# A change to a kernel

A Trainium2 kernel in raw Bass. Each change is traced through the code before it is run; then its result is given, and at the end why.

## The inputs

From the reference program:

~~~python
kernel_name = 'mk_adaln_d1_jaxref_r4_17a8f1'
_drawn_inputs = setup_inputs
def setup_inputs(seed: int=0):
    np.random.seed(seed)
    _w = jnp.asarray
    def _L0_attn_setup():
        import jax, jax.numpy as jnp
        import numpy as np
        B, S, D_MODEL, D_K = (4, 512, 256, 1)
        D_QKV = D_MODEL * D_K
        MASK_NEG = -9000000000000000.0
        def _scaled_dot_product_attention(q, k, v):
            d_k = k.shape[-1]
            scores = jnp.einsum('bqd,bkd->bqk', q, k) / jnp.sqrt(jnp.float32(d_k))
            scores = jnp.triu(scores, k=0)
            scores = jnp.where(scores == 0, MASK_NEG, scores)
            attn = jax.nn.softmax(scores, axis=-1)
            return jnp.einsum('bqk,bkd->bqd', attn, v)
        key = jax.random.key(seed)
        kx, kw = jax.random.split(key)
        x = jax.random.normal(kx, (B, S, D_MODEL), dtype=jnp.float32)
        W = jax.random.normal(kw, (D_MODEL, 3 * D_QKV), dtype=jnp.float32) * (1.0 / np.sqrt(D_MODEL))
        return {'x': x, 'W': W}
    _L0_attn_in = _L0_attn_setup()
    def _L0_ffn_setup():
        import jax, jax.numpy as jnp
        import numpy as np
        TOP_K = 2
        key = jax.random.key(seed)
        k1, k2, k3, k4, k5 = jax.random.split(key, 5)
        B, S, D, F, E = (2, 256, 256, 512, 8)
        return {'x': jax.random.normal(k1, (B, S, D), dtype=jnp.float32), 'router_kernel_DE': jax.random.normal(k2, (D, E), dtype=jnp.float32) * 0.02, 'kernel_gating_EDF': jax.random.normal(k3, (E, D, F), dtype=jnp.float32) * 0.02, 'kernel_up_EDF': jax.random.normal(k4, (E, D, F), dtype=jnp.float32) * 0.02, 'kernel_down_EFD': jax.random.normal(k5, (E, F, D), dtype=jnp.float32) * 0.02}
    _L0_ffn_in = _L0_ffn_setup()
    _L0_c = _w((lambda *s: np.random.randn(*s).astype(np.float32) * 0.05)(4, 256))
    _L0_wmod = _w((lambda *s: np.random.randn(*s).astype(np.float32) * 0.05)(256, 6 * 256) * 256 ** (-0.5))
    _d = {'L0_attn_x': _L0_attn_in['x'], 'L0_attn_W': _L0_attn_in['W'], 'L0_ffn_router_kernel_DE': _L0_ffn_in['router_kernel_DE'], 'L0_ffn_kernel_gating_EDF': _L0_ffn_in['kernel_gating_EDF'], 'L0_ffn_kernel_up_EDF': _L0_ffn_in['kernel_up_EDF'], 'L0_ffn_kernel_down_EFD': _L0_ffn_in['kernel_down_EFD'], 'L0_c': _L0_c, 'L0_wmod': _L0_wmod}
    _x0 = _d['L0_attn_x']
    _d['L0_attn_x'] = jax.random.normal(jax.random.fold_in(jax.random.key(seed), 1), (4, 1024, 256), dtype=_x0.dtype)
    del _x0
    return _d
def setup_inputs(seed=0):
    import zlib
    import numpy as np
    out = dict(_drawn_inputs(seed))
    spreads = {}
    factors = {'L0_ffn_router_kernel_DE': 8.0,
     'L0_ffn_kernel_gating_EDF': 8.0,
     'L0_ffn_kernel_up_EDF': 8.0,
     'L0_ffn_kernel_down_EFD': 8.0}
    for name, (base, spread) in spreads.items():
        noise = np.random.default_rng([zlib.crc32(name.encode()), seed]).standard_normal(out[name].shape)
        drawn = base * np.exp(spread * noise) if base else spread * noise
        out[name] = jnp.asarray(drawn.astype(out[name].dtype))
    for name, factor in factors.items():
        out[name] = (out[name] * factor).astype(out[name].dtype)
    return out
~~~

## The kernel

This version passes the check below. Parts that the changes do not touch are left out, as marked.

~~~python
from contextlib import ExitStack
import concourse.bass as bass
from concourse import mybir
fp32 = mybir.dt.float32
bf16 = mybir.dt.bfloat16
i32 = mybir.dt.int32
ALU = mybir.AluOpType
ACT = mybir.ActivationFunctionType
AX = mybir.AxisListType
P = 128
B, S, D = 4, 1024, 256
E, F = 8, 512
DC, FC = D // P, F // P
NT = S // P
# ... lines 15 to 17 left out
MASK_NEG = -9000000000000000.0
LOWEST = -3.4028234663852886e38
# ... lines 20 to 27 left out
ORDER = [0, 7, 1, 6, 2, 5, 3, 4]
# ... lines 29 to 35 left out
class Uses:
    def __init__(self, first, later, end, buffers):
        self.first, self.later, self.end, self.n = first, later, end, buffers
# ... lines 39 to 47 left out
    def buf(self, it, use):
        return self.at(it, use)[0]
    def full(self, it, use):
        _, k, rounds = self.at(it, use)
        return rounds + (k + 1)
# ... lines 53 to 68 left out
TP_MAIN, MISC_MAIN = main_uses()
TPU = Uses([("v", 0), ("v", 1), ("v", 2), ("v", 3)] + TP_MAIN,
           [("h", 4), ("h", 5), ("v", 0), ("v", 1), ("h", 6), ("v", 2), ("v", 3), ("h", 7)] + TP_MAIN,
           [("h", n) for n in range(4, 8)], 2)
MISCU = Uses(["vsum"] + [u for u in MISC_MAIN if u != "rank"],
# ... lines 74 to 79 stand in the diff
    ctx = ExitStack()
    with ctx:
        def sb(name, shape, dt=fp32):
            return ctx.enter_context(nc.sbuf_tensor(name, shape, dt))
        def pb(name, shape):
            return ctx.enter_context(nc.psum_tensor(name, shape, fp32))
        def sem(name):
            return ctx.enter_context(nc.semaphore(name))
# ... lines 88 to 96 left out
        before = sb("before", [P, P], bf16)
        ones = sb("ones", [P, P], bf16)
# ... lines 99 to 102 left out
        choice_rank = sb("choice_rank", [P, E])
        int_tmp = sb("int_tmp", [P, P], i32)
# ... lines 105 to 110 stand in the diff
        mod_now = sb("mod_now", [P, 2 * DC])
        silu_c = sb("silu_c", [P, DC, B])
# ... lines 113 to 117 left out
        pen = sb("pen", [P, S])
# ... lines 119 to 121 left out
        xr = sb("xr", [P, 4, D])
        x1 = sb("x1", [P, 2, D])
        h2 = sb("h2", [P, NT, D])
        h2_rows = sb("h2_rows", [P, NT, ROW])
        h2T = sb("h2T", [P, 2, D])
        hsum = sb("hsum", [P, DC, NT])
        vsum = sb("vsum", [NT, D])
# ... lines 129 to 133 left out
        stats2 = sb("stats2", [P, 6])
        mv2 = sb("mv2", [P, 2, 2])
# ... lines 136 to 142 stand in the diff
        pm_rows = sb("pm_rows", [P, NT, NT])
        pmT = sb("pmT", [NT, 2, P])
# ... lines 145 to 147 left out
        pick = sb("pick", [P, 2, NT, E])
        slot = sb("slot", [P, NT])
# ... lines 150 to 156 stand in the diff
        pad_at = sb("pad_at", [1, E])
        steps32 = sb("steps32", [P, NTT])
# ... lines 159 to 178 left out
        po = pb("po", [P, 512])
        pmisc = pb("pmisc", [P, 512])
        attn_in, router_in, cond_in, wmod_in = sem("attn_in"), sem("router_in"), sem("cond_in"), sem("wmod_in")
        expert_in, pads_out, mod_out, mod_in = sem("expert_in"), sem("pads_out"), sem("mod_out"), sem("mod_in")
        consts_made, pool_done, dve_done = sem("consts_made"), sem("pool_done"), sem("dve_done")
        pool_passed = sem("pool_passed")
        setup_pe, setup_dve, setup_act = sem("setup_pe"), sem("setup_dve"), sem("setup_act")
        x_in, xr_in = sem("x_in"), [sem(f"xr_in{n}") for n in range(4)]
        veps_made, rstd_made, shift_made, xn_made = sem("veps_made"), sem("rstd_made"), sem("shift_made"), sem("xn_made")
# ... lines 188 to 202 stand in the diff
        hin_in = [sem(f"hin_in{n}") for n in range(UN)]
        hTp_full, hinT_made = sem("hTp_full"), sem("hinT_made")
        gu_full, act_made, fused_made = sem("gu_full"), sem("act_made"), sem("fused_made")
        fTp_full, fusedT_made, y_full, y_made = sem("fTp_full"), sem("fusedT_made"), sem("y_full"), sem("y_made")
        extra_made = sem("extra_made")
        y_out = [sem(f"y_out{n}") for n in range(UN)]
        gb_in = [sem(f"gb_in{n}") for n in range(UN)]
        out_done = sem("out_done")
# ... lines 211 to 216 left out
        def _(sp):
            sp.dma_start(cond_sb, cond[:, :]).then_inc(cond_in, 16)
            sp.dma_start(xb[:, :, :], x[0, :, :].rearrange("(t p) d -> p t d", p=P)).then_inc(x_in, 16)
            sp.dma_start(attn_sb[:, :, :], attn_w.rearrange("(c p) n -> p c n", p=P)).then_inc(attn_in, 16)
            sp.dma_start(wmod_sb, w_mod.rearrange("(c p) n -> p c n", p=P)).then_inc(wmod_in, 16)
            sp.dma_start(router_sb[:, :, :], router.rearrange("(c p) n -> p c n", p=P)).then_inc(router_in, 16)
            sp.wait_ge(setup_dve, 4)
            sp.dma_start(mod_hbm[:, :], mod_flat[:, 0:3, :].rearrange("b j d -> b (j d)")).then_inc(mod_out, 16)
            sp.dma_start(gb_hbm[:, :], mod_flat[:, 3, :]).then_inc(mod_out, 16)
            sp.wait_ge(mod_out, 32)
            sp.dma_start(mod_rows[:, :, :, :].rearrange("p b j d -> p (b j d)"),
                         mod_hbm.rearrange("b n -> (b n)").unsqueeze(0).to_broadcast([P, B * 3 * D])).then_inc(mod_in, 16)
            sp.wait_ge(consts_made, 2)
            sp.dma_start(rows_hbm[DUMMY:DUMMY + P, :], pad_row[:, :]).then_inc(pads_out, 16)
            sp.dma_start(sum_hbm[TOK:TOK + P, :], pad_row[:, 0:D]).then_inc(pads_out, 16)
            def batch(b, first, last):
                if not last:
                    for n in range(2):
                        sp.wait_ge(sc_full[n], nth(b, SC_USES, 1))
                    sp.dma_start(xb[:, :, :], x[bass.ds(b + 1, 1), :, :].rearrange("a (t p) d -> p (a t) d", p=P)
# ... lines 237 to 248 stand in the diff
                    for e in range(E):
                        for dst, src in ((gate_sb, w_gate), (up_sb, w_up), (down_sb, w_down)):
                            sp.dma_start(dst[:, e, :, :], src[e].rearrange("(c p) n -> p c n", p=P)).then_inc(expert_in, 16)
            batch(0, True, False)
            with sp.Fori(1, B - 1) as b:
                batch(b, False, False)
            batch(B - 1, False, True)
            sp.wait_ge(table_made, 2)
            for e in range(E):
                at = sp.value_load(pad_i[0:1, e:e + 1], min_val=0, max_val=E * REG)
                sp.dma_start(rows_hbm[bass.ds(at, P), :], pad_row[:, :]).then_inc(padded, 16)
            sp.wait_ge(padded, 16 * E)
            sp.wait_ge(scattered, 16 * 2 * NTT)
            sp.wait_ge(pads_out, 32)
            def load_rows(t, n):
                at = sp.value_load(tile_row_i[0:1, bass.ds(t, 1)], min_val=0, max_val=DUMMY)
                sp.dma_start(hin[:, n, :], rows_hbm[bass.ds(at, P), :]).then_inc(hin_in[n], 16)
# ... lines 266 to 281 left out
        def _(pool):
            done = [0]
            def link(ins):
                done[0] += 1
                ins.then_inc(pool_done, 1)
                pool.wait_ge(pool_done, done[0])
            def passed():
                pool.sem_inc(pool_passed, 1)
# ... lines 290 to 299 left out
            link(pool.affine_select(out=before[:, :], in_=before[:, :], compare_op=ALU.is_ge, fill=0.0, base=-1,
                                    pattern=[[1, P]], channel_multiplier=-1))
# ... lines 302 to 308 stand in the diff
            link(pool.memset(pad_row[:, :], 0.0))
            for dst, pattern, n, base, per_row in (
# ... lines 311 to 317 left out
                link(pool.tensor_copy(dst, int_tmp[:, 0:n]))
            link(pool.iota(int_tmp[0:1, 0:TILES], pattern=[[1, TILES]], base=0, channel_multiplier=0))
# ... lines 320 to 327 stand in the diff
                        pool.wait_ge(h2_rows_made, nth(b, 1, 0))
                        passed()
# ... lines 330 to 332 left out
                    passed()
                    link(pool.tensor_copy(h2_rows[:, :, D:D + 3], extra[:, c, :, :]))
                for t in tiles:
                    pool.indirect_dma_start(
                        out=rows_hbm[:, :], out_offset=bass.IndirectOffsetOnAxis(ap=slot_i[:, c, t:t + 1], axis=0),
                        in_=h2_rows[:, t, :], in_offset=None).then_inc(scattered, 16)
                if c == 1 and NT - 1 in tiles:
                    pool.wait_ge(scattered, b * (16 * 2 * NT) + 16 * 2 * NT)
                    passed()
                    pool.sem_inc(rows_sent, 1)
            def inverse_deviation(b, pos):
# ... lines 344 to 372 stand in the diff
            batch(B - 1, False, True)
            pool.sem_clear(pool_done)
            done[0] = 0
            end_of(B - 1)
            for c in range(2):
                send_rows(B - 1, c, range(NT))
            def take_extra(t, n, arrived):
# ... lines 380 to 385 left out
                pool.indirect_dma_start(
                    out=gb_rows[:, n, :], out_offset=None, in_=gb_hbm[:, :],
                    in_offset=bass.IndirectOffsetOnAxis(ap=place_i[:, n, 1:2], axis=0)).then_inc(gb_in[n], 16)
# ... lines 389 to 416 left out
        def _(act):
# ... lines 418 to 420 left out
            def normalise(b, tiles):
                act.wait_ge(shift_made, nth(b, 1, 0))
                for t in tiles:
                    act.activation(xb[:, t, :], xb[:, t, :], ACT.Identity, bias=shift[:, t:t + 1],
                                   scale=rstd[:, t:t + 1]).then_inc(xn_made, 1)
# ... lines 426 to 435 left out
            def normalise_x1(b, pos):
                act.wait_ge(shift2_made, nth(b, NT, pos))
                act.activation(h2[:, ORDER[pos], :], x1[:, pos % 2, :], ACT.Identity,
                               bias=shift2[:, pos % 2:pos % 2 + 1], scale=rstd2[:, pos % 2:pos % 2 + 1]
# ... lines 440 to 444 left out
            def batch(b, first, last):
                act.wait_ge(mod_now_made, nth(b, 1, 0))
                for half in range(2):
                    act.wait_ge(sc_full[0], nth(b, SC_USES, half))
                    act.activation(hT[:, 0, half * HALF:(half + 1) * HALF], sc[0][:, half * HALF:(half + 1) * HALF],
                                   ACT.Identity, bias=mod_now[:, 0:1], scale=mod_now[:, DC:DC + 1]
                                   ).then_inc(sc_free[0], 1)
# ... lines 452 to 454 left out
                act.wait_ge(sc_full[0], nth(b, SC_USES, 2))
                act.copy(qT[:, 0, :], sc[0][:, :]).then_inc(sc_free[0], 1)
# ... lines 457 to 459 left out
                def v_out(i):
                    n = TPU.buf(b, ("v", i))
                    act.wait_ge(tp_full[n], TPU.full(b, ("v", i)))
                    act.copy(v_sb[:, 2 * i:2 * i + 2, :].rearrange("p t d -> p (t d)"), tp[n][:, :]
                             ).then_inc(tp_free[n], 1)
                def exponentials(pos):
                    qi = ORDER[pos]
# ... lines 467 to 473 stand in the diff
                v_out(0)
                v_out(1)
                if not first:
# ... lines 477 to 480 left out
                if not first:
                    h2T_out(b - 1, b, 7)
                for k in range(NT):
                    for g, n in groups_of(k):
# ... lines 485 to 490 stand in the diff
                        copy_rows(b - 1)
                    if k >= 2:
# ... lines 493 to 495 left out
                    if k in (1, 3) and not first:
# ... lines 497 to 528 left out
        def _(dve):
            done = [0]
            def link(ins):
                done[0] += 1
                ins.then_inc(dve_done, 1)
                dve.wait_ge(dve_done, done[0])
# ... lines 535 to 541 stand in the diff
                dve.wait_ge(x_in, b * 16 + 16)
                for t in tiles:
# ... lines 544 to 550 left out
                dve.tensor_scalar(veps[:, :], mv[:, :, 1], EPS, None, ALU.add).then_inc(veps_made, 1)
            def ln_shift(b):
                dve.wait_ge(rstd_made, nth(b, 1, 0))
                dve.scalar_tensor_tensor(out=shift[:, :], in0=mv[:, :, 0], scalar=-1.0, in1=rstd[:, :],
                                         op0=ALU.mult, op1=ALU.mult).then_inc(shift_made, 1)
            ln_stats(0, range(NT))
            ln_shift(0)
            dve.wait_ge(setup_pe, 2)
# ... lines 559 to 565 stand in the diff
            link(dve.tensor_copy(cols, pmisc[:, 0:2 * DC * B]))
            n = DC * B
            dve.tensor_scalar(cols[:, n:2 * n], cols[:, n:2 * n], 1.0, None, ALU.add).then_inc(setup_dve, 1)
            dve.wait_ge(setup_dve, 3)
# ... lines 570 to 573 left out
            sign, size = (pen[0:B, n * 2 * D:(n + 1) * 2 * D].rearrange("p (j d) -> p j d", j=2) for n in range(2))
            link(dve.tensor_scalar(sign, gates, 0.0, 2.0, ALU.is_ge, ALU.mult))
            link(dve.tensor_scalar(sign, sign, 1.0, None, ALU.subtract))
            link(dve.tensor_scalar(size, gates, -1.0, None, ALU.mult))
            link(dve.tensor_tensor(size, gates, size, ALU.max))
# ... lines 579 to 585 stand in the diff
            def mask(b, pos):
                qi = ORDER[pos]
                w = (NT - qi) * P
                buf = sc[pos % 2]
                dve.wait_ge(sc_full[pos % 2], nth(b, SC_USES, 3 + pos // 2))
                if pos >= 2:
# ... lines 592 to 604 stand in the diff
                if qi > 0:
                    dve.wait_ge(pm_made, nth(b, NT - 1, sum(1 for q in ORDER[:k] if q > 0)))
                    link(dve.scalar_tensor_tensor(out=rowsum[:, k:k + 1], in0=pm_rows[:, k, 0:1],
# ... lines 608 to 628 stand in the diff
                                  ).then_inc(veps2_made, 1)
            def shift_of(b, pos):
                dve.wait_ge(rstd2_made, nth(b, NT, pos))
# ... lines 632 to 642 stand in the diff
            def batch(b, first, last):
                done[0] = 0
                dve.sem_clear(dve_done)
                dve.tensor_copy(mod_now[:, :], mod_cols[:, :, bass.ds(b, 1)].rearrange("p j a -> p (j a)")
                                ).then_inc(mod_now_made, 1)
                dve.wait_ge(mod_now_made, nth(b, 1, 0))
                for half in range(2):
                    dve.wait_ge(sc_full[1], nth(b, SC_USES, half))
                    dve.tensor_scalar(hT[:, 1, half * HALF:(half + 1) * HALF], sc[1][:, half * HALF:(half + 1) * HALF],
                                      mod_now[:, DC + 1:DC + 2], mod_now[:, 1:2], ALU.mult, ALU.add
                                      ).then_inc(sc_free[1], 1)
# ... lines 654 to 676 stand in the diff
                dve.wait_ge(misc_full, MISCU.full(b, "vsum"))
                dve.tensor_copy(vsum[:, :], pmisc[0:NT, 0:D]).then_inc(misc_free, 1)
                dve.wait_ge(misc_free, MISCU.read(b, "vsum"))
                normaliser(b, 0)
                if not first:
                    logits_out(b, 7)
                    route_logits(b - 1, b)
                for k in range(1, NT):
                    if k + 1 < NT:
                        mask(b, k + 1)
                    if k >= NT - OWN_LG:
                        logits_out(b, k - (NT - OWN_LG))
                    if k == 4 and not first:
                        route_slots(b - 1, b)
                    if k >= 2:
# ... lines 692 to 700 stand in the diff
                        ln_stats(b + 1, range(k // 2 * NT // 2, (k // 2 + 1) * NT // 2))
                    if k == 5 and not last:
# ... lines 703 to 705 left out
            rank3 = choice_rank[:, :].unsqueeze(1).to_broadcast([P, NT, E])
# ... lines 707 to 709 left out
            def route_logits(b, it):
                dve.wait_ge(misc_free, MISCU.read(it, ("lg", NT - 1)))
                link(dve.tensor_reduce(s0, lg[:, :, :], AX.X, ALU.max))
                dve.tensor_tensor(p3, lg[:, :, :], wide(s0), ALU.subtract).then_inc(routed_exp, 1)
            def route_choice(b, c):
# ... lines 715 to 719 left out
                top, one_hot = (s0, s1)[c], pick[:, c, :, :]
                link(dve.tensor_reduce(top, p3, AX.X, ALU.max))
                link(dve.tensor_tensor(t3, p3, wide(top), ALU.is_equal))
                link(dve.tensor_tensor(t3, t3, rank3, ALU.mult))
                link(dve.tensor_reduce(s3, t3, AX.X, ALU.max))
                link(dve.tensor_tensor(one_hot, t3, wide(s3), ALU.is_equal))
# ... lines 726 to 737 stand in the diff
                for c in range(2):
                    counted(dve.tensor_copy(extra[:, c, :, 1:3], token_of[:, bass.ds(b * NT, NT), :]))
                dve.wait_ge(misc_full, MISCU.full(it, "rank"))
                dve.tensor_tensor(t3, pmisc[:, 0:NT * E].rearrange("p (t e) -> p t e", e=E), region3, ALU.add
                                  ).then_inc(misc_free, 1)
# ... lines 743 to 746 left out
                counted(dve.tensor_tensor(extra[:, 1, :, 0], s2, s0, ALU.mult))
                dve.wait_ge(misc_free, MISCU.read(it, "rank"))
                for c in range(2):
                    link(dve.tensor_tensor(q3, t3, pick[:, c, :, :], ALU.mult))
                    link(dve.tensor_reduce(slot[:, :], q3, AX.X, ALU.add))
                    ins = dve.tensor_copy(slot_i[:, c, :], slot[:, :])
# ... lines 753 to 759 stand in the diff
            batch(B - 1, False, True)
            dve.sem_clear(dve_done)
# ... lines 762 to 773 stand in the diff
            for c in range(2):
                route_choice(B - 1, c)
            route_slots(B - 1, B)
            dve.wait_ge(misc_full, MISCU.full(B, "rank") + 1)
            link(dve.tensor_copy(count[:, :], pmisc[:, 0:E]))
# ... lines 779 to 836 left out
        def _(pe):
            pe.wait_ge(consts_made, 1)
            pe.wait_ge(cond_in, 16)
            for c in range(DC):
                mm = pe.transpose(pmisc[:, c * B:(c + 1) * B], cond_sb[:, c * P:(c + 1) * P], ident[0:B, 0:B])
            mm.then_inc(setup_pe, 1)
            pe.wait_ge(attn_in, 16)
            for j in range(2):
                for f in range(DC):
                    for c in range(DC):
                        o = (j * DC + f) * D + c * P
                        mm = pe.transpose(sc[0][:, o:o + P], attn_sb[:, c, j * D + f * P:j * D + (f + 1) * P], ident[:, :])
            mm.then_inc(setup_pe, 1)
            pe.wait_ge(setup_dve, 1)
            for i in range(DC):
                for f in range(DC):
                    mm = pe.matmul(po[:, i * D:(i + 1) * D], hT[:, 0, f * D + i * P:f * D + (i + 1) * P],
# ... lines 854 to 857 left out
            for j in range(2 * DC):
                for c in range(DC):
                    mm = pe.matmul(pmisc[:, j * B:(j + 1) * B], wmod_sb[:, c, j * P:(j + 1) * P], silu_c[:, c, :],
                                   start=(c == 0), stop=(c == DC - 1))
            mm.then_inc(setup_pe, 1)
            for half in range(2):
                for c in range(DC):
                    o = 2 * D + half * 512
                    mm = pe.matmul(sc[1][0:B, half * 512:(half + 1) * 512], silu_c[:, c, :],
# ... lines 867 to 869 left out
            def h2_transposed(b, it, pos):
                u = ("h", pos)
                pe.wait_ge(h2_made, nth(b, NT, pos))
                pe.wait_ge(tp_free[TPU.buf(it, u)], TPU.full(it, u))
                for c in range(DC):
                    mm = pe.transpose(tp[TPU.buf(it, u)][:, c * P:(c + 1) * P], h2[:, ORDER[pos], c * P:(c + 1) * P],
                                      ident[:, :])
                mm.then_inc(tp_full[TPU.buf(it, u)], 1)
            def logits(it_h, it, pos):
                pe.wait_ge(tp_free[TPU.buf(it_h, ("h", pos))], TPU.read(it_h, ("h", pos)))
                pe.wait_ge(misc_free, MISCU.full(it, ("lg", pos)))
                for c in range(DC):
                    mm = pe.matmul(pmisc[:, 0:E], h2T[:, pos % 2, c * P:(c + 1) * P], router_sb[:, c, :],
                                   start=(c == 0), stop=(c == DC - 1))
                mm.then_inc(misc_full, 1)
# ... lines 885 to 891 stand in the diff
                        mm = pe.matmul(sc[pos % 2][:, o:o + n], qT[:, c, qi * P:(qi + 1) * P],
                                       hT[:, c, qi * P + o:qi * P + o + n], start=(c == 0), stop=(c == DC - 1))
# ... lines 894 to 900 stand in the diff
                    for i in range(n):
                        j = g + i
                        mm = pe.matmul(po[:, 0:D], probT[:, pos % 2, j * P:(j + 1) * P], v_sb[:, qi + j, :],
                                       start=(j == 0), stop=(j == NT - 1 - qi and qi == 0))
                if qi > 0:
                    pe.wait_ge(misc_free, MISCU.read(b, ("pm", pos)))
                    mm = pe.matmul(po[:, 0:D], pmT[:, pos % 2, :], vsum[:, :], start=False, stop=True)
                mm.then_inc(po_full, 1)
            def v_product(b, i):
                u = ("v", i)
                pe.wait_ge(tp_free[TPU.buf(b, u)], TPU.full(b, u))
# ... lines 912 to 929 stand in the diff
                        for c in range(DC):
                            mm = pe.transpose(sc[c][:, t * P:(t + 1) * P], xb[:, t, c * P:(c + 1) * P], ident[:, :])
                            if t == (half + 1) * NT // 2 - 1:
# ... lines 933 to 974 stand in the diff
                    if 1 <= k and k + 1 < NT:
                        scores(b, k + 1)
                    if k >= NT - OWN_LG:
                        logits(b, b, k - (NT - OWN_LG))
                    if k == 4 and not first:
# ... lines 980 to 982 left out
                    pe.wait_ge(exp_made, nth(b, NT, k))
                    for g, n in groups_of(k):
                        u = ("p", k, g)
                        pe.wait_ge(tp_free[TPU.buf(b, u)], TPU.full(b, u))
                        for i in range(n):
# ... lines 988 to 993 stand in the diff
                        pe.transpose(pmisc[0:NT, 0:P], pm_rows[:, k, :], ident[:, :]).then_inc(misc_full, 1)
                    if k >= NT - OWN_H:
                        h2_transposed(b, b, k - (NT - OWN_H))
# ... lines 997 to 1001 left out
            for pos in range(4, NT):
                h2_transposed(B - 1, B, pos)
# ... lines 1004 to 1011 stand in the diff
                return nc.values_load_multi_w_load_instructions(
                    tile_exp_i[0:1, bass.ds(t, n)], engines=[mybir.EngineType.PE], min_val=0, max_val=E - 1)[1]
            def rows_t(t, n, arrived, first=False):
                pe.wait_ge(hin_in[n], arrived)
                if not first:
                    pe.wait_ge(hinT_made, t)
                for c in range(DC):
                    mm = pe.transpose(tp[0][:, c * P:(c + 1) * P], hin[:, n, c * P:(c + 1) * P], ident[:, :])
                mm.then_inc(hTp_full, 1)
            def gate_up(t, par, e, early=False):
# ... lines 1022 to 1024 left out
                for w, buf in ((gate_sb, sc[0]), (up_sb, sc[1])):
                    for c in range(DC):
                        mm = pe.matmul(buf[:, par * F:(par + 1) * F], hinT[:, par, c * P:(c + 1) * P],
# ... lines 1028 to 1030 left out
            def fused_t(t, par, first=False):
# ... lines 1032 to 1034 left out
                for f in range(FC):
                    mm = pe.transpose(tp[1][:, f * P:(f + 1) * P], fused[:, par, f * P:(f + 1) * P], ident[:, :])
                mm.then_inc(fTp_full, 1)
            def down(t, par, e, early=False):
# ... lines 1039 to 1041 left out
                for f in range(FC):
                    mm = pe.matmul((po if par == 0 else pmisc)[:, 0:D], fusedT[:, par, f * P:(f + 1) * P],
# ... lines 1044 to 1093 left out
~~~

## The check

Each version is built for the chip and then run in the instruction-level simulator with its race detector on. The run must end, and the outputs must be finite and agree with the reference within bounds. A version can fail by a data race, a semaphore race, a deadlock, NaN or inf, wrong values, a read of memory that it has not written, or a refusal by the build. The simulator fills memory that was never written with NaN and refuses most reads of bytes that still belong to an earlier tile.

## Change 1, to the kernel above

~~~diff
--- before.py
+++ after.py
@@ -74,6 +74,7 @@
              [("lg", 3), ("lg", 4), ("lg", 5), ("lg", 6), "vsum", ("lg", 7)] + MISC_MAIN,
              [("lg", n) for n in range(3, 8)] + ["rank"], 1)
 SC_USES = 3 + NT // 2
+SC_FREED = 3
 def nth(batch, per_batch, k):
     return batch * per_batch + (k + 1)
 def build(nc, x, attn_w, router, w_gate, w_up, w_down, cond, w_mod, out):
@@ -105,6 +106,7 @@
         token_of = sb("token_of", [P, NTT, 2])
         attn_sb = sb("attn_sb", [P, DC, 3 * D])
         qk_sb = sb("qk_sb", [P, DC, D])
+        wv_sb = sb("wv_sb", [P, DC, D])
         router_sb = sb("router_sb", [P, DC, E])
         mod_rows = sb("mod_rows", [P, B, 3, D])
         mod_cols = sb("mod_cols", [P, 2 * DC, B])
@@ -136,7 +138,6 @@
         veps2 = sb("veps2", [P, 2])
         rstd2 = sb("rstd2", [P, 2])
         shift2 = sb("shift2", [P, 2])
-        rowmax = sb("rowmax", [P, NT])
         negmax = sb("negmax", [P, NT])
         rowsum = sb("rowsum", [P, NT])
         rinv = sb("rinv", [P, NT])
@@ -150,7 +151,8 @@
         extra = sb("extra", [P, 2, NT, 3])
         slot_i = sb("slot_i", [P, 2, NT], i32)
         chosen = sb("chosen", [P, NT, E], bf16)
-        seen = sb("seen", [P, NT + 1, E], bf16)
+        seen = sb("seen", [P, E], bf16)
+        added = sb("added", [P, E])
         count = sb("count", [P, E])
         tiles_of = sb("tiles_of", [P, E])
         end_of = sb("end_of", [P, E])
@@ -188,15 +190,16 @@
         mod_now_made = sem("mod_now_made")
         tp_full, tp_free = [sem(f"tp_full{n}") for n in range(2)], [sem(f"tp_free{n}") for n in range(2)]
         sc_full, sc_free = [sem(f"sc_full{n}") for n in range(2)], [sem(f"sc_free{n}") for n in range(2)]
-        po_full, po_free = sem("po_full"), sem("po_free")
+        po_full = sem("po_full")
         misc_full, misc_free = sem("misc_full"), sem("misc_free")
-        hsum_made = sem("hsum_made")
+        hsum_made, wv_made = sem("hsum_made"), sem("wv_made")
         masked, exp_made, pm_made = sem("masked"), sem("exp_made"), sem("pm_made")
         x1_made, x1_stored = sem("x1_made"), [sem(f"x1_stored{n}") for n in range(2)]
         veps2_made, rstd2_made, shift2_made = sem("veps2_made"), sem("rstd2_made"), sem("shift2_made")
-        xn2_made, h2_scaled, h2_made = sem("xn2_made"), sem("h2_scaled"), sem("h2_made")
+        xn2_made, h2_made = sem("xn2_made"), sem("h2_made")
         h2_rows_made = sem("h2_rows_made")
         routed_exp, exp_routed = sem("routed_exp"), sem("exp_routed")
+        seen_made = sem("seen_made")
         chosen_made, slots_made, scattered = sem("chosen_made"), sem("slots_made"), sem("scattered")
         rows_sent = sem("rows_sent")
         table_made, padded = sem("table_made"), sem("padded")
@@ -237,12 +240,13 @@
                                  ).then_inc(x_in, 16)
                 for pos in range(-1, NT):
                     if pos + 1 < NT:
-                        sp.wait_ge(x1_made, nth(b, NT, pos + 1))
+                        if not (first and pos + 1 < 4):
+                            sp.wait_ge(x1_made, b * NT + (pos + 1 - 4 + 2))
                         tile = b * NT + ORDER[pos + 1]
                         sp.dma_start(xr[:, (pos + 1) % 4, :], x_rows[bass.ds(tile * P, P), :]
                                      ).then_inc(xr_in[(pos + 1) % 4], 16)
                     if pos >= 0:
-                        sp.wait_ge(x1_made, nth(b, NT, pos + 4))
+                        sp.wait_ge(x1_made, nth(b, NT, pos + 1))
                         tile = b * NT + ORDER[pos]
                         sp.dma_start(sum_hbm[bass.ds(tile * P, P), :], x1[:, pos % 2, :]).then_inc(x1_stored[pos % 2], 16)
                 if first:
@@ -302,7 +306,7 @@
             link(pool.memset(ones[:, :], 1.0))
             link(pool.memset(neg_col[:, :], MASK_NEG))
             link(pool.memset(pm_rows[:, :, :].rearrange("p a b -> p (a b)"), 0.0))
-            link(pool.memset(seen[:, 0, :], 0.0))
+            link(pool.memset(seen[:, :], 0.0))
             link(pool.memset(lower8[:, :, :].rearrange("p a b -> p (a b)"), 1.0))
             link(pool.affine_select(out=lower8[:, :, :], in_=lower8[:, :, :], compare_op=ALU.is_ge, fill=0.0, base=0,
                                     pattern=[[1, E], [-1, E]], channel_multiplier=0))
@@ -320,8 +324,13 @@
             link(pool.tensor_copy(tile_no[:, :], int_tmp[0:1, 0:TILES]))
             pool.nop().then_inc(consts_made, 1)
             pool.wait_ge(mod_in, 16)
+            pool.wait_ge(attn_in, 16)
             def mod_row(b, n):
                 return mod_rows[:, bass.ds(b, 1), n, :].rearrange("p a d -> p (a d)")
+            def scale_wv(b):
+                for c in range(DC):
+                    ins = pool.tensor_tensor(wv_sb[:, c, :], attn_sb[:, c, 2 * D:3 * D], mod_row(b, 0), ALU.mult)
+                ins.then_inc(wv_made, 1)
             def send_rows(b, c, tiles):
                 if 0 in tiles:
                     if c == 0:
@@ -344,29 +353,38 @@
                 pool.wait_ge(veps2_made, nth(b, NT, pos))
                 pool.tensor_tensor(rstd2[:, pos % 2:pos % 2 + 1], veps2[:, pos % 2:pos % 2 + 1],
                                    minus_half[:, 0:1], ALU.pow).then_inc(rstd2_made, 1)
-            def shift_h2(b, pos):
-                pool.wait_ge(h2_scaled, nth(b, NT, pos))
+            def modulate_h2(b, pos):
+                pool.wait_ge(xn2_made, nth(b, NT, pos + 2))
                 passed()
+                link(pool.tensor_tensor(h2[:, ORDER[pos], :], h2[:, ORDER[pos], :], mod_row(b, 2), ALU.mult))
                 pool.tensor_tensor(h2[:, ORDER[pos], :], h2[:, ORDER[pos], :], mod_row(b, 1), ALU.add
                                    ).then_inc(h2_made, 1)
             def end_of(b):
                 inverse_deviation(b, NT - 1)
                 for pos in range(NT - 3, NT):
-                    shift_h2(b, pos)
+                    modulate_h2(b, pos)
             def batch(b, first, last):
                 pool.sem_clear(pool_done)
                 done[0] = 0
                 if not first:
-                    end_of(b - 1)
+                    inverse_deviation(b - 1, NT - 1)
+                    modulate_h2(b - 1, NT - 3)
+                    for pos in (NT - 2, NT - 1):
+                        modulate_h2(b - 1, pos)
                 for k in range(1, NT):
                     if k == 4 and not last:
                         pool.wait_ge(veps_made, nth(b + 1, 1, 0))
                         pool.tensor_tensor(rstd[:, :], veps[:, :], minus_half[:, :], ALU.pow).then_inc(rstd_made, 1)
                     inverse_deviation(b, k - 1)
+                    if k == 2 and not last:
+                        pool.wait_ge(misc_full, MISCU.full(b, "vsum"))
+                        passed()
+                        scale_wv(b + 1)
                     if k >= 4 and not first:
                         send_rows(b - 1, (k - 4) // 2, range((k % 2) * NT // 2, (k % 2 + 1) * NT // 2))
                     if k >= 3:
-                        shift_h2(b, k - 3)
+                        modulate_h2(b, k - 3)
+            scale_wv(0)
             batch(0, True, False)
             with pool.Fori(1, B - 1) as b:
                 batch(b, False, False)
@@ -467,7 +485,7 @@
                     w = (NT - qi) * P
                     act.wait_ge(masked, nth(b, NT, pos))
                     act.activation(prob[:, pos % 2, 0:w], prob[:, pos % 2, 0:w], ACT.Exp,
-                                   bias=negmax[:, pos:pos + 1], accum_out=rowsum[:, pos:pos + 1]).then_inc(exp_made, 1)
+                                   scale=-1.0, bias=negmax[:, pos:pos + 1], accum_out=rowsum[:, pos:pos + 1]).then_inc(exp_made, 1)
                     if qi > 0:
                         act.activation(pm_rows[:, pos, 0:qi], negmax[:, pos:pos + 1].to_broadcast([P, qi]),
                                        ACT.Exp, bias=neg_col[:, :]).then_inc(pm_made, 1)
@@ -485,6 +503,9 @@
                         u = TPU.buf(b, ("p", k, g))
                         act.wait_ge(tp_full[u], TPU.full(b, ("p", k, g)))
                         act.copy(probT[:, k % 2, g * P:(g + n) * P], tp[u][:, 0:n * P]).then_inc(tp_free[u], 1)
+                    if ORDER[k] > 0:
+                        act.wait_ge(misc_full, MISCU.full(b, ("pm", k)))
+                        act.copy(pmT[:, k % 2, :], pmisc[0:NT, 0:P]).then_inc(misc_free, 1)
                     if k + 1 < NT:
                         exponentials(k + 1)
                     if k == 0 and not first:
@@ -535,7 +556,7 @@
             def counted(ins):
                 done[0] += 1
                 ins.then_inc(dve_done, 1)
-            for s, n in ((tp_free[0], 1), (tp_free[1], 1), (x1_made, 4), (xn2_made, 2), (x1_stored[0], 16),
+            for s, n in ((tp_free[0], 1), (tp_free[1], 1), (xn2_made, 2), (x1_stored[0], 16),
                          (x1_stored[1], 16)):
                 dve.nop().then_inc(s, n)
             def ln_stats(b, tiles):
@@ -559,7 +580,7 @@
             wT = hT
             dve.tensor_copy(wT[:, 0, :], sc[0][:, :]).then_inc(setup_dve, 1)
             dve.wait_ge(setup_pe, 3)
-            dve.tensor_scalar(qk_sb[:, :, :].rearrange("p c d -> p (c d)"), po[:, :], float(D) ** -0.5, None, ALU.mult
+            dve.tensor_scalar(qk_sb[:, :, :].rearrange("p c d -> p (c d)"), po[:, :], -float(D) ** -0.5, None, ALU.mult
                               ).then_inc(setup_dve, 1)
             dve.wait_ge(setup_pe, 4)
             cols = mod_cols[:, :, :].rearrange("p j b -> p (j b)")
@@ -579,7 +600,7 @@
             link(dve.tensor_scalar(size, size, 0.25, None, ALU.max))
             dve.tensor_tensor(gates, size, sign, ALU.mult).then_inc(setup_dve, 1)
             dve.wait_ge(setup_dve, 4)
-            for s in (po_free, misc_free, sc_free[0], sc_free[1], rows_sent):
+            for s in (x1_made, misc_free, rows_sent, seen_made):
                 dve.nop().then_inc(s, 1)
             dve.wait_ge(consts_made, 2)
             dve.wait_ge(mod_in, 16)
@@ -592,13 +613,10 @@
                     use = ("p", pos - 2, groups_of(pos - 2)[-1][0])
                     dve.wait_ge(tp_full[TPU.buf(b, use)], TPU.full(b, use))
                 link(dve.tensor_tensor(buf[:, 0:P], buf[:, 0:P], upper[:, :], ALU.mult))
-                link(dve.tensor_scalar(pen[:, 0:w], buf[:, 0:w], 0.0, MASK_NEG, ALU.is_equal, ALU.mult))
+                link(dve.tensor_scalar(pen[:, 0:w], buf[:, 0:w], 0.0, -MASK_NEG, ALU.is_equal, ALU.mult))
                 dve.tensor_tensor_reduce(out=prob[:, pos % 2, 0:w], in0=buf[:, 0:w], in1=pen[:, 0:w], scale=1.0,
-                                         scalar=MASK_NEG if qi > 0 else LOWEST, op0=ALU.add, op1=ALU.max,
-                                         accum_out=rowmax[:, pos:pos + 1]).then_inc(sc_free[pos % 2], 1)
-                dve.wait_ge(sc_free[pos % 2], b * SC_USES + (3 + pos // 2 + 2))
-                dve.tensor_scalar(negmax[:, pos:pos + 1], rowmax[:, pos:pos + 1], -1.0, None, ALU.mult
-                                  ).then_inc(masked, 1)
+                                         scalar=-MASK_NEG if qi > 0 else -LOWEST, op0=ALU.add, op1=ALU.min,
+                                         accum_out=negmax[:, pos:pos + 1]).then_inc(masked, 1)
             def normaliser(b, k):
                 qi = ORDER[k]
                 dve.wait_ge(exp_made, nth(b, NT, k))
@@ -608,21 +626,14 @@
                                                   scalar=float(P * qi), in1=rowsum[:, k:k + 1],
                                                   op0=ALU.mult, op1=ALU.add))
                 link(dve.reciprocal(rinv[:, k:k + 1], rowsum[:, k:k + 1]))
-            def pmT_out(b, k):
-                if ORDER[k] > 0:
-                    dve.wait_ge(misc_full, MISCU.full(b, ("pm", k)))
-                    dve.tensor_copy(pmT[:, k % 2, :], pmisc[0:NT, 0:P]).then_inc(misc_free, 1)
             def residual(b, pos):
                 dve.wait_ge(po_full, nth(b, NT, pos))
                 dve.wait_ge(xn2_made, nth(b, NT, pos))
                 dve.wait_ge(x1_stored[pos % 2], b * (8 * NT) + 16 * (pos // 2 + 1))
+                dve.wait_ge(xr_in[pos % 4], b * 32 + 16 * (pos // 4 + 1))
                 dve.scalar_tensor_tensor(out=x1[:, pos % 2, :], in0=po[:, 0:D], scalar=rinv[:, pos:pos + 1],
-                                         in1=mod_rows[:, bass.ds(b, 1), 0, :].rearrange("p a d -> p (a d)"),
-                                         op0=ALU.mult, op1=ALU.mult).then_inc(po_free, 1)
-                dve.wait_ge(po_free, b * NT + (pos + 2))
-                dve.wait_ge(xr_in[pos % 4], b * 32 + 16 * (pos // 4 + 1))
-                dve.tensor_tensor(x1[:, pos % 2, :], x1[:, pos % 2, :], xr[:, pos % 4, :], ALU.add).then_inc(x1_made, 1)
-                dve.wait_ge(x1_made, b * NT + (pos + 5))
+                                         in1=xr[:, pos % 4, :], op0=ALU.mult, op1=ALU.add).then_inc(x1_made, 1)
+                dve.wait_ge(x1_made, b * NT + (pos + 2))
                 link(dve.bn_stats(stats2[:, :], x1[:, pos % 2, :]))
                 link(dve.bn_aggr(mv2[:, pos % 2, :], stats2[:, :]))
                 dve.tensor_scalar(veps2[:, pos % 2:pos % 2 + 1], mv2[:, pos % 2, 1:2], EPS, None, ALU.add
@@ -632,11 +643,6 @@
                 n = pos % 2
                 dve.scalar_tensor_tensor(out=shift2[:, n:n + 1], in0=mv2[:, n, 0:1], scalar=-1.0, in1=rstd2[:, n:n + 1],
                                          op0=ALU.mult, op1=ALU.mult).then_inc(shift2_made, 1)
-            def scale_h2(b, pos):
-                dve.wait_ge(xn2_made, nth(b, NT, pos + 2))
-                dve.tensor_tensor(h2[:, ORDER[pos], :], h2[:, ORDER[pos], :],
-                                  mod_rows[:, bass.ds(b, 1), 2, :].rearrange("p a d -> p (a d)"), ALU.mult
-                                  ).then_inc(h2_scaled, 1)
             def logits_out(it, pos):
                 dve.wait_ge(misc_full, MISCU.full(it, ("lg", pos)))
                 dve.tensor_copy(lg[:, ORDER[pos], :], pmisc[:, 0:E]).then_inc(misc_free, 1)
@@ -654,23 +660,19 @@
                 if not first:
                     shift_of(b - 1, NT - 2)
                     residual(b - 1, NT - 1)
-                    scale_h2(b - 1, NT - 3)
                     logits_out(b, 3)
                 dve.wait_ge(sc_full[1], nth(b, SC_USES, 2))
                 dve.tensor_copy(qT[:, 1, :], sc[1][:, :]).then_inc(sc_free[1], 1)
                 if not first:
                     shift_of(b - 1, NT - 1)
-                    scale_h2(b - 1, NT - 2)
                     logits_out(b, 4)
                 mask(b, 0)
-                if not first:
-                    scale_h2(b - 1, NT - 1)
-                    logits_out(b, 5)
-                for c in range(DC):
-                    dve.wait_ge(sc_free[c], b * SC_USES + 3)
+                dve.wait_ge(sc_free[0], b * SC_FREED + 2)
                 dve.tensor_reduce(hsum[:, :, :].rearrange("p c t -> p (c t)"),
                                   hT[:, :, :].rearrange("p c (t s) -> p (c t) s", s=P), AX.X, ALU.add
                                   ).then_inc(hsum_made, 1)
+                if not first:
+                    logits_out(b, 5)
                 if not first:
                     logits_out(b, 6)
                 mask(b, 1)
@@ -692,9 +694,6 @@
                         shift_of(b, k - 2)
                     residual(b, k - 1)
                     normaliser(b, k)
-                    pmT_out(b, k)
-                    if k >= 3:
-                        scale_h2(b, k - 3)
                     if k in (1, 2) and not first:
                         route_choice(b - 1, k - 1)
                     if k in (1, 3) and not last:
@@ -726,12 +725,7 @@
                 if c == 0:
                     link(dve.scalar_tensor_tensor(out=p3, in0=one_hot, scalar=-2.0, in1=p3, op0=ALU.mult, op1=ALU.add))
                     return
-                link(dve.tensor_tensor(chosen[:, :, :], pick[:, 0, :, :], pick[:, 1, :, :], ALU.add))
-                for t in range(NT):
-                    ins = dve.tensor_tensor(seen[:, t + 1, :], seen[:, t, :], chosen[:, t, :], ALU.add)
-                    if t < NT - 1:
-                        link(ins)
-                ins.then_inc(chosen_made, 1)
+                dve.tensor_tensor(chosen[:, :, :], pick[:, 0, :, :], pick[:, 1, :, :], ALU.add).then_inc(chosen_made, 1)
                 dve.tensor_tensor(s2, s1, s0, ALU.subtract).then_inc(routed_exp, 1)
             def route_slots(b, it):
                 dve.wait_ge(rows_sent, nth(b, 1, 0))
@@ -753,7 +747,8 @@
                     if c == 0:
                         link(ins)
                 ins.then_inc(slots_made, 1)
-                link(dve.tensor_copy(seen[:, 0, :], seen[:, NT, :]))
+                link(dve.tensor_reduce(added[:, :], chosen[:, :, :].rearrange("p t e -> p e t"), AX.X, ALU.add))
+                dve.tensor_tensor(seen[:, :], seen[:, :], added[:, :], ALU.add).then_inc(seen_made, 1)
             batch(0, True, False)
             with dve.Fori(1, B - 1) as b:
                 batch(b, False, False)
@@ -762,12 +757,9 @@
             done[0] = 0
             shift_of(B - 1, NT - 2)
             residual(B - 1, NT - 1)
-            scale_h2(B - 1, NT - 3)
             logits_out(B, 3)
             shift_of(B - 1, NT - 1)
-            scale_h2(B - 1, NT - 2)
             logits_out(B, 4)
-            scale_h2(B - 1, NT - 1)
             for pos in range(5, NT):
                 logits_out(B, pos)
             route_logits(B - 1, B)
@@ -885,7 +877,8 @@
             def scores(b, pos):
                 qi = ORDER[pos]
                 w = (NT - qi) * P
-                pe.wait_ge(sc_free[pos % 2], nth(b, SC_USES, 3 + pos // 2))
+                if pos >= 2:
+                    pe.wait_ge(masked, nth(b, NT, pos - 2))
                 for o in range(0, w, 512):
                     n = min(512, w - o)
                     for c in range(DC):
@@ -894,7 +887,7 @@
                 mm.then_inc(sc_full[pos % 2], 1)
             def values(b, pos):
                 qi = ORDER[pos]
-                pe.wait_ge(po_free, nth(b, NT, pos))
+                pe.wait_ge(x1_made, nth(b, NT, pos))
                 for g, n in groups_of(pos):
                     u = ("p", pos, g)
                     pe.wait_ge(tp_free[TPU.buf(b, u)], TPU.read(b, u))
@@ -912,18 +905,24 @@
                 for t in (2 * i, 2 * i + 1):
                     for c in range(DC):
                         mm = pe.matmul(tp[TPU.buf(b, u)][:, (t % 2) * D:(t % 2 + 1) * D], hT[:, c, t * P:(t + 1) * P],
-                                       attn_sb[:, c, 2 * D:3 * D], start=(c == 0), stop=(c == DC - 1))
+                                       wv_sb[:, c, :], start=(c == 0), stop=(c == DC - 1))
                 mm.then_inc(tp_full[TPU.buf(b, u)], 1)
             def ranks(b, it):
                 pe.wait_ge(chosen_made, nth(b, 1, 0))
                 pe.wait_ge(misc_free, MISCU.full(it, "rank"))
                 pe.matmul(pmisc[:, 0:NT * E], before[:, :], chosen[:, :, :].rearrange("p t e -> p (t e)"),
                           start=True, stop=False)
-                pe.matmul(pmisc[:, 0:NT * E], ones[:, :], seen[:, 0:NT, :].rearrange("p t e -> p (t e)"),
-                          start=False, stop=True).then_inc(misc_full, 1)
+                for n in range(1, NT):
+                    pe.matmul(pmisc[:, n * E:NT * E], ones[:, :], chosen[:, 0:NT - n, :].rearrange("p t e -> p (t e)"),
+                              start=False, stop=False)
+                pe.wait_ge(seen_made, nth(b, 1, 0))
+                pe.matmul(pmisc[:, 0:NT * E].rearrange("p (t e) -> p t e", e=E), ones[:, :],
+                          seen[:, :].unsqueeze(1).to_broadcast([P, NT, E]), start=False, stop=True).then_inc(misc_full, 1)
             def batch(b, first, last):
-                for c in range(DC):
-                    pe.wait_ge(sc_free[c], nth(b, SC_USES, 0))
+                if first:
+                    pe.wait_ge(setup_dve, 4)
+                else:
+                    pe.wait_ge(masked, nth(b - 1, NT, NT - 1))
                 for half in range(2):
                     for t in range(half * NT // 2, (half + 1) * NT // 2):
                         pe.wait_ge(xn_made, nth(b, NT, t))
@@ -933,42 +932,41 @@
                                 mm.then_inc(sc_full[c], 1)
                 if not first:
                     values(b - 1, NT - 1)
-                    h2_transposed(b - 1, b, 4)
-                    logits(b - 1, b, 3)
                 for f in range(DC):
                     for c in range(DC):
-                        pe.wait_ge(sc_free[c], b * SC_USES + 3)
+                        pe.wait_ge(sc_free[c], b * SC_FREED + 2)
                     for half in range(2):
                         for c in range(DC):
                             mm = pe.matmul(sc[f][:, half * HALF:(half + 1) * HALF], qk_sb[:, c, f * P:(f + 1) * P],
                                            hT[:, c, half * HALF:(half + 1) * HALF], start=(c == 0), stop=(c == DC - 1))
                     mm.then_inc(sc_full[f], 1)
-                if not first:
-                    h2_transposed(b - 1, b, 5)
-                    logits(b, b, 4)
+                    if not first:
+                        h2_transposed(b - 1, b, 4 + f)
+                        logits(b - 1 if f == 0 else b, b, 3 + f)
+                pe.wait_ge(wv_made, nth(b, 1, 0))
                 v_product(b, 0)
                 v_product(b, 1)
                 if not first:
                     h2_transposed(b - 1, b, 6)
+                for f in range(DC):
+                    pe.wait_ge(sc_free[f], b * SC_FREED + 3)
+                scores(b, 0)
+                if not first:
                     logits(b, b, 5)
-                for f in range(DC):
-                    pe.wait_ge(sc_free[f], b * SC_USES + 4)
-                scores(b, 0)
                 v_product(b, 2)
                 v_product(b, 3)
                 if not first:
                     h2_transposed(b - 1, b, 7)
+                scores(b, 1)
+                if not first:
                     logits(b, b, 6)
-                scores(b, 1)
                 pe.wait_ge(hsum_made, nth(b, 1, 0))
                 pe.wait_ge(misc_free, MISCU.full(b, "vsum"))
                 for c in range(DC):
-                    mm = pe.matmul(pmisc[0:NT, 0:D], hsum[:, c, :], attn_sb[:, c, 2 * D:3 * D],
+                    mm = pe.matmul(pmisc[0:NT, 0:D], hsum[:, c, :], wv_sb[:, c, :],
                                    start=(c == 0), stop=(c == DC - 1))
                 mm.then_inc(misc_full, 1)
-                if not first:
-                    logits(b, b, 7)
-                for i in range(NT // 2):
+                for i in (2, 3):
                     pe.wait_ge(tp_free[TPU.buf(b, ("v", i))], TPU.read(b, ("v", i)))
                 for k in range(NT):
                     qi = ORDER[k]
@@ -988,6 +986,8 @@
                             mm = pe.transpose(tp[TPU.buf(b, u)][:, i * P:(i + 1) * P],
                                               prob[:, k % 2, (g + i) * P:(g + i + 1) * P], ident[:, :])
                         mm.then_inc(tp_full[TPU.buf(b, u)], 1)
+                    if k == 0 and not first:
+                        logits(b, b, 7)
                     if qi > 0:
                         pe.wait_ge(pm_made, nth(b, NT - 1, sum(1 for q in ORDER[:k] if q > 0)))
                         pe.wait_ge(misc_free, MISCU.full(b, ("pm", k)))
@@ -1004,8 +1004,9 @@
                 logits(B - 1 if pos == 4 else B, B, pos - 1)
             logits(B, B, NT - 1)
             ranks(B - 1, B)
+            pe.wait_ge(seen_made, B + 1)
             pe.wait_ge(misc_free, MISCU.read(B, "rank"))
-            pe.matmul(pmisc[:, 0:E], ones[:, :], seen[:, NT, :], start=True, stop=True).then_inc(misc_full, 1)
+            pe.matmul(pmisc[:, 0:E], ones[:, :], seen[:, :], start=True, stop=True).then_inc(misc_full, 1)
             pe.wait_ge(table_made, 2)
             pe.wait_ge(expert_in, 16 * 3 * E)
             def experts_of(t, n):
~~~

### Trace

1. The hunks in order.
- `SC_FREED = 3`; new `wv_sb` (2 KiB per partition); `rowmax` dropped; `seen` becomes `[P, E]`; `added` is new.
- Semaphores `po_free` and `h2_scaled` go; `wv_made` and `seen_made` come.
- SP: new `x1_made` thresholds for `xr` loads and `x1` stores.
- Pool: memset of all of `seen`; wait on `attn_in`; `scale_wv`; `modulate_h2` does multiply and add.
- ACT: `scale=-1.0` in Exp; takes over the `pmT` copy and its `misc_free`.
- DVE: nop lists, negated `qk_sb`, mask with min, shorter `residual`, no `pmT_out` or `scale_h2`, new `hsum` wait, new `chosen`/`seen` updates.
- PE: `scores`, `values`, `v_product`, `ranks`, batch order and the final count matmul.

2. Sign of the scores. `-float(D) ** -0.5` is minus one sixteenth, so `sc` holds the negated score. The `upper` product leaves 0 or -0.0, both equal to 0.0, so `pen` is +9e15 there. The reduce writes the negated masked score, and its min, seeded with `-MASK_NEG` or `-LOWEST`, is minus the row maximum. Exp of `-1*prob + negmax` is exp(score - max). `pm_rows` still computes exp(negmax - 9e15). The arithmetic agrees.

3. Is `sc` protected without mask's `sc_free`? Each `sc_free[n]` now gets two `hT` halves and one `qT` copy per batch: 3. With no starting nop, batch 0 waits for 2 then 3, batch 1 for 5 then 6. `sc_full` keeps 2+1+4 = 7 per batch.
- Transposes: the first batch waits `setup_dve` 4, after the setup reads of `sc`. Later ones wait `masked` 8b, the last mask, and DVE's mask 6 on `sc[0]` precedes it.
- `scores` positions 0 and 1 follow waits on both `sc_free[f]` at b*3+3. Position 2 waits `masked` b*8+1, position 7 waits b*8+6: the last reader of the same buffer each time.

4. `mask` lost the wait after its reduce. Does the next `pen` write overtake the reduce's read? The next mask runs its `upper` product through `link` first, and the `dve_done` wait covers an instruction behind the reduce on the Vector engine's strict FIFO (the Trainium skill, PSUM page). `negmax` has no same-engine reader left; ACT reads it after `masked`, which the reduce itself increments.

5. `hsum` waits only `sc_free[0]`, while half of `hT` is DVE's own writing. The skill's Vector page says the automatic DRAIN after every DVE op does not make a same-engine read-after-write safe, so a wait or an explicit drain is needed here. `mask(b, 0)` stands before it and waits `sc_full[0]` from `scores(b, 0)`, which PE issues only after `sc_free[1]` reaches b*3+3. Both `hT[:, 1]` halves have signalled by then. Closed by that chain.

6. `x1_made` starts at 1, and residual (b, pos) brings it to b*8+pos+2.
- `values(b, pos)` waits b*8+pos+1: residual pos-1 has read `po`. Position 0 of batch 0 passes on the nop, after `setup_dve` 4.
- The `xr` load of p waits b*8+p-2: residual p-4. Batch 1, p=0 waits 6, which is residual 4 of batch 0; p=7 of batch 0 waits 5, residual 3. Loads 0 to 3 of batch 0 have no former reader.
- The store waits b*8+pos+2, exactly its residual.
`residual` waits `xr_in`, `x1_stored` and `xn2_made` before the write; its PSUM input is only one of two.

7. The gate moves into `wv_sb`. Both the v products and the `vsum` product use it, so every summand carries the column factor. `scale_wv(0)` follows `mod_in` and `attn_in`. PE waits `wv_made` b+1; batch b's k=2 makes b+2. Can Pool overwrite weights still in use? It waits `misc_full` for `vsum`, and PE issues all four v products ahead of `vsum`; matmuls complete in program order. The two c writes touch separate bytes and the increment rides on the last.

8. `modulate_h2` waits `xn2_made` b*8+pos+3, the ACT write with two starting nops. Multiply goes through `link`, then the in-place add increments `h2_made`. `pool_done` is cleared at each batch start after its last `link` has been waited for. Factor row 2 and shift row 1 are the former ones.

9. `pmT` on ACT: DVE formerly wrote it after residual k-1. What keeps `pmT[k % 2]` from being overwritten while `values(k-2)` reads it? ACT waits `misc_full` for pm k. The call site of `values` inside the PE loop is left out, but `values(b-1, NT-1)` at the next batch start indicates one position of lag, and `probT[k % 2]`, written by ACT on the same kind of PE signal, needs the same order. PE order then closes it. At k=1 the old user is position 7, read at the batch start before.
`misc_free` has two incrementing engines, but there is one buffer, and PE issues each use only after the previous release.

10. PE order against the use lists. tp uses: h4, h5, v0, v1, h6, v2, v3, h7, matching `TPU`. misc uses: lg3, lg4, lg5, lg6, vsum, lg7, matching `MISCU`; lg7 now follows the k=0 transposes, and position 0 has no pm use (`ORDER[0]` is 0).
A cycle? `mask(b, 0)` needs `scores(b, 0)`, now before lg5. DVE makes `hsum` before taking lg5 and lg6, and PE issues `scores(b, 1)` before lg6 without needing mask 1. `vsum` then needs lg6 released and `hsum_made`, both earlier on DVE. h5 needs Pool after residual 7, whose `values` PE issued at batch start. At k=4 ACT's `pmT` depends on the rank release, which DVE makes before residual 3; the routing exponentials stand at ACT's k of 1 and 3. No cycle appears.
Dropping the waits for v0 and v1 is covered by v2 and v3, later uses of the same two tp buffers.

11. Ranks. Shift n adds `chosen[0:8-n]` to tiles n to 7, so tile 1 gets tile 0, tile 7 gets 0 through 6; the broadcast `seen` adds former batches. The first matmul starts over all 64 columns, and the rest accumulate. `seen` stays at most 32, exact in bf16.
`seen_made` starts at 1: ranks(0) passes at 1, ranks(3) needs 4, made by `route_slots(2)`. The final count waits 5. DVE updates `seen` after `misc_full` for rank, so PE's reads are over. The initial zeros come from Pool before `consts_made` 2, which DVE passed before it could signal `chosen_made`. `added` is linked before use.

12. Space grows by about 2 KiB per partition; the total cannot be formed from the printed lines. The step-0 broadcast operand and three-dimensional output are ordinary free-dimension patterns.

13. No fault followed through. The riskiest new access is ACT's write to `pmT[:, k % 2, :]`, closed by `act.wait_ge(misc_full, MISCU.full(b, ("pm", k)))` with PE order; next is the `wv_sb` overwrite, closed by the `vsum` wait. The forecast is a pass, with residual doubt over left-out lines and the space total.

Verdict before the run: it passes the check (chance of passing: 80 in 100).

### Result

The version passed the check.

## Why change 1 passed

A near version failed with a data race:

~~~text
PsumBankConflict: PSUM bank conflict (core 0): DVE READ(sc1) and the earlier PE WRITE(sc1) both use PSUM bank 4, partitions 0-31, and nothing orders them: the earlier instruction is PE instruction #34 and engine DVE is only synchronized with PE instructions through #26.
Prior Instruction I-3182 :  PE Matmult out=[dt.float32@sc1_set+384:[[1024, 128], [1, 128]]] in=[dt.float32@ident_set:[[128, 128], [1, 128]], dt.float32@xb_set+896:[[2048, 128], [1, 128]]] start_tensor_calc=True stop_tensor_calc=True is_transpose=True tile_size=(128, 128) tile_position=(0, 0)  update:S[sc_full1]++1
[cut]
~~~

From that version to this one:

~~~diff
--- before.py
+++ after.py
@@ -920,5 +920,7 @@
                           seen[:, :].unsqueeze(1).to_broadcast([P, NT, E]), start=False, stop=True).then_inc(misc_full, 1)
             def batch(b, first, last):
-                if not first:
+                if first:
+                    pe.wait_ge(setup_dve, 4)
+                else:
                     pe.wait_ge(masked, nth(b - 1, NT, NT - 1))
                 for half in range(2):
@@ -965,5 +967,5 @@
                                    start=(c == 0), stop=(c == DC - 1))
                 mm.then_inc(misc_full, 1)
-                for i in range(NT // 2):
+                for i in (2, 3):
                     pe.wait_ge(tp_free[TPU.buf(b, ("v", i))], TPU.read(b, ("v", i)))
                 for k in range(NT):
~~~

Easiest to break was the first batch's transposes into `sc`. The earlier kernel held them with `pe.wait_ge(sc_free[c], nth(b, SC_USES, 0))`. In batch 0 that wait could pass only on the `sc_free` nops, which DVE issued after `dve.wait_ge(setup_dve, 4)`. Change 1 removes both. `pe.wait_ge(setup_dve, 4)` restores the order, because the fourth increment rides on the last setup instruction for `gates`.

The near version had no such line. By the printed loops, with `po` taken as one matmul per (i, f), PE setup issues 2 + 8 + 4 + 8 + 4 = 26 instructions. That matches "only synchronized with PE instructions through #26". Transposes then alternate `sc[0]` and `sc[1]`, so #34 is t = 3, c = 1: offset 384 in `sc1`, input 3*256 + 128 = 896, as printed.

The conflicting DVE read is likely the left-out step that takes the gates from `sc[1]`; the message cuts it off. `xn_made` does not order it: it follows `ln_shift(0)`, which DVE runs before that setup work.

The deciding rule is in the message and the Trainium skill's PSUM page: two engines may not use one bank and quadrant unordered, and the chip does not arbitrate. The other difference only drops waits that v2 and v3 cover.

The trace in hindsight. The forecast was right. Step 3 decided it: "The first batch waits `setup_dve` 4, after the setup reads of `sc`" is exactly the line the near version lacked, though step 13 ranked `pmT` and `wv_sb` as riskier.

No step's conclusion here is false. In step 8, "two starting nops" is loose: the printed loop issues one nop that adds 2 to `xn2_made`.

Step 9 rested on the left-out call of `values` in the PE loop. Step 10 placed the routing exponentials "at ACT's k of 1 and 3", whose body is left out, and used the buffer rotation in the left-out `Uses.at`. Step 12 could not form the space total. The pass settles the build's space question, and for the simulated run the `pmT` order and the absence of a cycle. It settles nothing about the chip.

To carry over. When a change deletes a free semaphore's starting increment that was issued after setup, and the wait that it let pass, check the first trip separately: that increment may have been the only order between setup's PSUM reads and the first PE write to the same bank.
